# A change to a kernel

A Trainium2 kernel in raw Bass. Each change is traced through the code before it is run; then its result is given, and at the end why.

## The inputs

From the reference program:

~~~python
kernel_name = 'mk_conv_seq_d2_conv_nhwc512_r4_3c9ce2'
~~~

The reference program's inputs, by name, type and shape:

~~~text
x: float32 [4, 32, 32, 128]
L0_conv_attn_mask: float32 [16, 64, 64]
L0_conv_norm1_g: float32 [128]
L0_conv_norm1_b: float32 [128]
L0_conv_qkv_w: float32 [384, 128]
L0_conv_qkv_b: float32 [384]
L0_conv_proj_w: float32 [128, 128]
L0_conv_proj_b: float32 [128]
L0_conv_norm2_g: float32 [128]
L0_conv_norm2_b: float32 [128]
L0_conv_fc1_w: float32 [1024, 128]
L0_conv_fc1_b: float32 [1024]
L0_conv_fc2_w: float32 [128, 512]
L0_conv_fc2_b: float32 [128]
L1_conv_Wq: float32 [128, 16]
L1_conv_bq: float32 [16]
L1_conv_Wk: float32 [128, 16]
L1_conv_bk: float32 [16]
L1_conv_Wv: float32 [128, 128]
L1_conv_bv: float32 [128]
L1_conv_gamma: float32 [1]
~~~

## The kernel

This version passes the check below. Parts that the changes do not touch are left out, as marked.

~~~python
from contextlib import ExitStack
import concourse.bass as bass
import numpy as np
from concourse import mybir
F32 = mybir.dt.float32
F16 = mybir.dt.float16
BF16 = mybir.dt.bfloat16
ALU = mybir.AluOpType
ACT = mybir.ActivationFunctionType
AX = mybir.AxisListType
B, H, W, DIM = 4, 32, 32, 128
WIN, SHIFT = 8, 4
HEADS, HD = 16, 8
NWIN = (H // WIN) * (W // WIN)
WTOK = WIN * WIN
PAIRS = NWIN * B // 2
TOK = B * H * W
CHUNK = 512
CHUNKS = TOK // CHUNK
TPC = CHUNK // 128
HIDDEN = 4 * DIM
HBLK = HIDDEN // 128
CQK = DIM // 8
NB = H * W
BT = NB // 128
EPS = 1e-5
WSCALE = 64.0
MSCALE = 256.0
RSCALE = 1024.0
ROWS = 32
HP = HEADS // 2
MAXROW = 3 * HD
def at(start, size):
    return bass.ds(start, size)
def build(nc, t):
    ctx = ExitStack()
    with ctx:
        def sb(name, shape, dt=F32):
            return ctx.enter_context(nc.sbuf_tensor(name, shape, dt))
        def sem(name):
            return ctx.enter_context(nc.semaphore(name))
# ... lines 42 to 91 left out
        mask_f = until_mlp.enter_context(nc.sbuf_tensor("mask_f", [128, 2, NWIN, WTOK], F32))
        mask16 = until_mlp.enter_context(nc.sbuf_tensor("mask16", [128, 3, 2, NWIN, WTOK], BF16))
        xn_all = until_mlp.enter_context(nc.sbuf_tensor("xn_all", [128, PAIRS, 2, 128], F16))
        v_hi = until_mlp.enter_context(nc.sbuf_tensor("v_hi", [128, 2, HP, 2, 2, HD + 1], F16))
        v_lo = until_mlp.enter_context(nc.sbuf_tensor("v_lo", [128, 2, HP, 2, 2, HD + 1], F16))
        q_rows = until_mlp.enter_context(nc.sbuf_tensor("q_rows", [128, 2, HEADS, ROWS], F16))
        k_rows = until_mlp.enter_context(nc.sbuf_tensor("k_rows", [128, 2, HEADS, ROWS], F16))
        k_t = until_mlp.enter_context(nc.sbuf_tensor("k_t", [128, 2, 4, 4, 128], F16))
        ps = ctx.enter_context(nc.psum_tensor("ps", [128, 8, 512], F32))
# ... lines 101 to 162 left out
        def wait(eng, s, value):
            if not isinstance(value, int) or value > 0:
                eng.wait_ge(s, value)
        block = ctx.enter_context(nc.Block())
        REST = ((fc1_w, "fc1_w"), (fc1_b, "fc1_b"), (fc2_w, "fc2_w"), (ident, "ident"), (proj_b, "proj_b"),
                (cols, "cols"), (fg_w, "fg_w"), (fg_b, "fg_b"), (wv, "wv"), (ones, "ones"))
        REST_LOADS = 16 * len(REST)
# ... lines 170 to 192 left out
        AT_BANK, PRJ_BANK, YT_BANK, OUT_BANK = 4, 5, 0, 7
        GATE_BANK, UP_BANK = (1, 2), (3, 6)
        def in_range(c, lag):
            return not isinstance(c, int) or 0 <= c - lag < CHUNKS
        def mlp_pool(pool):
            def rstd_of(c, u):
# ... lines 199 to 206 left out
            def low_of_a(c, u):
                pool.wait_ge(a_hi, c + 1)
                wait(pool, a_turned, c - 1)
                pool.tensor_tensor(al[:, u].rearrange("p t d -> p (t d)"),
                                   a_all[:, at(c * TPC, TPC)].rearrange("p t e h d -> p (t e h d)"),
                                   ah[:, u].rearrange("p t d -> p (t d)"), ALU.subtract).then_inc(a_lo, 1)
            def low_of_y(c, u):
                pool.wait_ge(l2_hi, c + 1)
                wait(pool, l2_turned, c - 1)
                pool.tensor_tensor(yl[:, u, :], yn[:, u, :], yh[:, u, :], ALU.subtract).then_inc(l2_lo, 1)
            def residual(c, u):
                pool.wait_ge(rest_loaded, REST_LOADS)
                wait(pool, x1_ready, c - 1)
                pool.tensor_tensor(xb[:, u], x_all[:, at(c * TPC, TPC)],
                                   proj_b[:].unsqueeze(1).broadcast_to([128, TPC, DIM]), ALU.add).then_inc(xb_ready, 1)
            def body(c, u):
                if in_range(c, 0):
                    rstd_of(c, u)
                if in_range(c, -1):
                    low_of_a(c + 1, 1 - u)
                if in_range(c, 0):
                    low_of_y(c, u)
                if in_range(c, -1):
                    residual(c + 1, 1 - u)
# ... lines 231 to 243 left out
            def pads():
                pool.wait_ge(xb_ready, 3)
                for k, (rows, value) in enumerate(((f_rows[64:128], 0.0), (g_rows[64:128], 0.0), (mh[:], 0.0),
                                                   (g_rows[64:65], MSCALE), (g_rows[96:97], 1.0))):
                    wait(pool, pads_set, k)
                    pool.memset(rows, value).then_inc(pads_set, 1)
                pool.wait_ge(pads_set, 5)
            return body, early, pads
        def mlp_pe(pe):
            def fc1(b, v, k):
                if k == 0:
                    pe.wait_ge(l2_ready, b + 1)
                for block_, bank, done, used in ((HBLK + k, GATE_BANK[k % 2], gate_done, silu_done),
                                                 (k, UP_BANK[k % 2], up_done, h_done)):
                    wait(pe, used, b * HBLK + k - 1)
                    for n, (ws, ys) in enumerate(((0, 0), (1, 0), (0, 1))):
                        last = pe.matmul(ps[:, bank, :], fc1_w16[:, ws, 128 * block_:128 * block_ + 128],
                                         y_t[:, v, ys, :], start=(n == 0), stop=(n == 2))
                    last.then_inc(done, 1)
            def fc2(b, k):
                if k == 0:
                    wait(pe, x2_done, b)
                pe.wait_ge(h_done, b * HBLK + k + 1)
                pe.matmul(ps[:, OUT_BANK, :], fc2_ws[:, k, :], hid[:, k % 2, :], start=(k == 0), stop=False,
                          skip_group_check=True).then_inc(h_used, 1)
            def project(c, u):
                pe.wait_ge(at_ready, c + 1)
                wait(pe, x1_ready, c)
                for k in range(TPC):
                    for n, (xs, ws) in enumerate(((0, 0), (0, 1), (1, 0))):
                        last = pe.matmul(ps[:, PRJ_BANK, 128 * k:128 * k + 128], a_t[:, u, k, xs, :],
                                         proj_w16[:, ws, :], start=(k == 0 and n == 0), stop=(n == 2),
                                         skip_group_check=True)
                last.then_inc(prj_done, 1)
            def turn_a_waits(c):
                pe.wait_ge(a_lo, c + 1)
                wait(pe, at_ready, c)
            def turn_a(u):
                out = ps[:, AT_BANK, :].bitcast(F16).rearrange("p (t s q) -> p t s q", t=TPC, s=2)
                for s, src in enumerate((ah, al)):
                    for k in range(TPC):
                        for e in range(2):
                            for r in range(2):
                                rows = slice(64 * r, 64 * r + 64)
                                last = pe.transpose(out[rows, k, s, 64 * e:64 * e + 64],
                                                    src[rows, u, k, 64 * e:64 * e + 64], ident16[rows, rows])
                last.then_inc(a_turned, 1)
            def turn_y(c, u):
                pe.wait_ge(l2_lo, c + 1)
                wait(pe, l2_ready, c)
                out = ps[:, YT_BANK, :].bitcast(F16).rearrange("p (s t q) -> p s t q", s=2, t=TPC)
                for s, src in enumerate((yh, yl)):
                    for k in range(TPC):
                        last = pe.transpose(out[:, s, k, :], src[:, u, 128 * k:128 * k + 128], ident16[:])
                last.then_inc(l2_turned, 1)
            def body(c, u):
                v = 1 - u
                if in_range(c, 0):
                    project(c, u)
                if in_range(c, 1):
                    for k in range(HBLK):
                        fc1(c - 1, v, k)
                        if 1 <= k < HBLK - 1:
                            fc2(c - 1, k - 1)
                if in_range(c, -1):
                    turn_a_waits(c + 1)
                if in_range(c, 1):
                    fc2(c - 1, HBLK - 2)
                if in_range(c, -1):
                    turn_a(v)
                if in_range(c, 0):
                    turn_y(c, u)
                if in_range(c, 1):
                    fc2(c - 1, HBLK - 1)
                    for k in range(TPC):
                        last = pe.matmul(ps[:, OUT_BANK, 128 * k:128 * k + 128], x1[:, v, k, :], ident[:],
                                         start=False, stop=True, skip_group_check=True)
                    last.then_inc(mlp_done, 1)
            def early(left):
# ... lines 323 to 332 left out
                if left == 0:
                    turn_y(0, 0)
                    turn_a_waits(1)
                    turn_a(1)
            return body, early
        def mlp_dve(dve):
            def hidden(b, k):
# ... lines 340 to 357 left out
            def statistics(c, u):
                dve.wait_ge(l2_stats, c * 2 + 1)
                dve.memset(wait_here[:], 0.0)
                for k in range(TPC):
                    last = dve.bn_aggr(mv2[:, u, k, :], stats2[:, u, k, :])
                last.then_inc(l2_stats, 1)
# ... lines 364 to 370 left out
            def turned_a(c, u):
                dve.wait_ge(a_turned, c + 1)
                wait(dve, prj_done, c - 1)
                dve.tensor_copy(a_t[:, u].rearrange("p t s q -> p (t s q)"), ps[:, AT_BANK, :].bitcast(F16))\
                    .then_inc(at_ready, 1)
            def turned_y(c, u):
                dve.wait_ge(l2_turned, c + 1)
                dve.tensor_copy(y_t[:, u].rearrange("p s q -> p (s q)"), ps[:, YT_BANK, :].bitcast(F16))\
                    .then_inc(l2_ready, 1)
            def body(c, u):
                if in_range(c, 0):
                    residual_sum(c, u)
                if in_range(c, 1):
                    hidden(c - 1, 0)
                if in_range(c, 0):
                    statistics(c, u)
                if in_range(c, 1):
                    hidden(c - 1, 1)
                if in_range(c, 0):
                    normalise(c, u)
                if in_range(c, 1):
                    hidden(c - 1, 2)
                    hidden(c - 1, 3)
                if in_range(c, -1):
                    turned_a(c + 1, 1 - u)
                if in_range(c, 0):
                    turned_y(c, u)
            def early(left):
# ... lines 399 to 412 left out
                if left == 0:
                    turned_y(0, 0)
                    turned_a(1, 1)
            return body, early
        def mlp_act(act):
            def gate(b, k):
                act.wait_ge(gate_done, b * HBLK + k + 1)
                wait(act, h_done, b * HBLK + k - 1)
                act.activation(sg[:, k % 2, :], ps[:, GATE_BANK[k % 2], :], ACT.Silu,
                               bias=fc1_bias[:, HBLK + k:HBLK + k + 1], scale=1.0 / WSCALE).then_inc(silu_done, 1)
            def high_of_a(c, u):
                act.wait_ge(norm_done, min(c * TPC + TPC, PAIRS) if isinstance(c, int) else PAIRS)
                wait(act, a_turned, c - 1)
                wait(act, a_lo, c - 1)
# ... lines 427 to 429 left out
            def high_of_y(c, u):
                act.wait_ge(l2_norm, c + 1)
                wait(act, l2_turned, c - 1)
                act.activation(yh[:, u, :], yn[:, u, :], ACT.Copy).then_inc(l2_hi, 1)
            def body(c, u):
                if in_range(c, 2):
                    act.wait_ge(mlp_done, c - 1)
                    act.activation(x2_all[:, :, at(c * 2 - 4, 2), :],
                                   ps[:, OUT_BANK, :].rearrange("p (w b q) -> p b w q", w=2, b=B),
                                   ACT.Identity, bias=cols[:, 0:1], scale=1.0).then_inc(x2_done, 1)
                if in_range(c, 1):
                    gate(c - 1, 0)
                    gate(c - 1, 1)
                if in_range(c, -1):
                    high_of_a(c + 1, 1 - u)
                if in_range(c, 1):
                    gate(c - 1, 2)
                if in_range(c, 0):
                    high_of_y(c, u)
                if in_range(c, 1):
                    gate(c - 1, 3)
            def early(left):
# ... lines 452 to 460 left out
                if left == 1:
                    high_of_a(1, 1)
                    high_of_y(0, 0)
                    act.activation(fc2_ws[:].rearrange("p k d -> p (k d)"), fc2_w[:].rearrange("p k d -> p (k d)"),
                                   ACT.Copy, scale=1.0 / WSCALE).then_inc(fc2_w_ready, 1)
            return body, early
        with ExitStack() as st:
            def tmp(name, shape, dt=F32):
                return st.enter_context(nc.sbuf_tensor(name, shape, dt))
# ... lines 470 to 496 left out
            FIRST, LAST = -2, PAIRS + 2
            LOOP_FROM, LOOP_TO = 4, PAIRS - 2
            EARLY = 3
            def nothing(c):
                pass
# ... lines 502 to 511 left out
            def first_steps(eng, body, norm=nothing, low=nothing, turn=nothing):
                peeled(body, norm, low, turn, range(FIRST, 0))
# ... lines 514 to 521 left out
            def steps(eng, body, mlp_early, **parts):
                first_steps(eng, body, **parts)
                other_steps(eng, body, mlp_early, **parts)
            def valid(n, lag):
                return not isinstance(n, int) or 0 <= n - lag < PAIRS
            def turned_keys(copy, u, groups):
                for j in groups:
                    rows = slice(ROWS * j, ROWS * j + ROWS)
                    last = copy(k_t[rows, u, j], t1_ps[rows, 1])
                return last
            ATTN = ((sel33, "sel33"), (rope, "rope"), (identb, "identb"), (proj_w, "proj_w"))
            @block.sync
            def _(sp):
                for c in range(CHUNKS):
                    sp.dma_start(x_all[:, TPC * c:TPC * c + TPC, :],
                                 t["x"][:, TPC * c:TPC * c + TPC, :]).then_inc(x_loaded[c], 16)
                for dst, name in REST:
                    sp.dma_start(dst[:], t[name]).then_inc(rest_loaded, 16)
            @block.tensor
            def _(pe):
                def ln_turn(c):
                    pe.wait_ge(ln_lo, c + 1)
                    wait(pe, ln_ready, c)
                    out = ps[:, PV_BANK, :].bitcast(F16).rearrange("p (t s q) -> p t s q", s=2, t=TPC)
                    for s, src in enumerate((xh, xl)):
                        for k in range(TPC):
                            last = pe.transpose(out[:, k, s, :], src[:, c % 2, 128 * k:128 * k + 128], ident16[:])
# ... lines 549 to 561 left out
                def project(out, i, cols):
                    for n, (xs, ws) in enumerate(((0, 0), (0, 1), (1, 0))):
                        pe.matmul(out, xn_all[:, at(i, 1), xs, :].rearrange("p a q -> p (a q)"),
                                  qkv_w16[:, ws, cols], start=(n == 0), stop=False, skip_group_check=True)
                    return pe.matmul(out, sel33[:], qkv_b16[:, cols], start=False, stop=True,
                                     skip_group_check=True)
                def scores(bank, left, right, w, side, parts):
                    for part in range(parts):
                        for b in range(2):
                            mm = mask16[:, part, side, at(w, 1), :].broadcast_to([128, 8, WTOK])
                            pe.matmul(ps[:, bank + b, :].rearrange("p (h k) -> p h k", h=8), identb[:], mm,
                                      start=(part == 0), stop=False, skip_group_check=True)
                    for h in range(HEADS):
                        for e in range(2):
                            last = pe.matmul(
                                ps[64 * e:64 * e + 64, bank + h // 8, WTOK * (h % 8):WTOK * (h % 8) + WTOK],
                                left(h, e), right(h, e), start=False, stop=True, skip_group_check=True)
                    return last
                def turn(out, rows):
                    for c in range(4):
                        last = pe.transpose(out[:, c, :], rows[:, 4 * c:4 * c + 4, :].rearrange("p h r -> p (h r)"),
                                            ident16[:])
                    return last
                def body(n, it, u, parts):
                    v = 1 - u
                    def queries(buf, par):
                        return lambda h, e: buf[:, par, h // 4, 64 * e:64 * e + 64]
                    def keys(par):
                        return lambda h, e: k_t[:, par, h % 4, h // 4, 64 * e:64 * e + 64]
                    if valid(n, -2):
                        wait(pe, rope_done, n + 2)
                        pe.wait_ge(ln_ready, (n + 2) // TPC + 1 if isinstance(n, int) and n < LOOP_FROM else CHUNKS)
                        project(qkv_ps[:, 0:2 * DIM], n + 2, slice(0, 2 * DIM)).then_inc(qk_done, 1)
                    if valid(n, 0):
                        wait(pe, kd_ready, n + 1)
                        wait(pe, ka_ready, n + 1)
                        wait(pe, max_done, n)
                        scores(S_BANK, queries(q_t, u), keys(u), it, 0, parts).then_inc(s_done, 1)
                    if valid(n, 1):
                        wait(pe, q2_ready, n)
                        wait(pe, exp_done, n - 1)
                        scores(ST_BANK, keys(v), queries(q_t2, v), it if u else it - 1, 1, parts).then_inc(st_done, 1)
                    if valid(n, -1):
                        wait(pe, lo_done, n + 2)
                        wait(pe, kd_ready, n + 1)
                        wait(pe, ka_ready, n + 1)
                        turn(t1_ps[:, 0], q_rows[:, v])
                        turn(t1_ps[:, 1], k_rows[:, v]).then_inc(t1_done, 1)
                    if valid(n, 3):
                        wait(pe, plo_done, n - 2)
                        wait(pe, norm_done, n - 3)
                        pe.wait_ge(ln_ready, CHUNKS)
                        for hp in range(HP):
                            out = pv_ps[:, hp].rearrange("p e r d -> p (e r d)")
                            for k, (p, w) in enumerate(((p_hi, v_hi), (p_hi, v_lo), (p_lo, v_hi))):
                                last = pe.matmul(out, p[:, v, 2 * hp:2 * hp + 2, :].rearrange("p h q -> p (h q)"),
                                                 w[:, v, hp].rearrange("p e r d -> p (e r d)"),
                                                 start=(k == 0 and hp == 0), stop=(k == 2), skip_group_check=True)
                        last.then_inc(pv_done, 1)
                    if valid(n, 1):
                        wait(pe, vlo_done, n - 1)
                        wait(pe, q2_ready, n)
                        project(v_ps, n - 1, slice(2 * DIM, 3 * DIM)).then_inc(v_done, 1)
                    if valid(n, 0):
                        wait(pe, mlo_done, n + 1)
                        wait(pe, q2_ready, n)
                        turn(t2_ps, q_rows[:, u]).then_inc(t2_done, 1)
# ... lines 629 to 638 left out
            def _(dve):
                for rows in (k_t, q_rows, k_rows):
                    dve.memset(rows[:].bitcast(F32), 0.0).then_inc(rows_set, 1)
                dve.wait_ge(rows_set, 3)
                dve.memset(k_rows[:, :, :, MAXROW:MAXROW + 2], MSCALE).then_inc(rows_set, 1)
# ... lines 644 to 690 left out
                def body(n, it, u):
                    v = 1 - u
                    if valid(n, -2):
                        dve.wait_ge(qk_done, n + 3)
                        wait(dve, r_done, n + 1)
                        x = qkv_ps[:, 0:2 * DIM].rearrange("p (a h d) -> p a h d", a=2, h=HEADS)
                        for dst, k in ((ta, 0), (tb, 1)):
                            last = dve.tensor_tensor(dst[:, u], x,
                                                     rope[:, k].unsqueeze(2).broadcast_to([128, 2, HEADS, HD]), ALU.mult)
                        last.then_inc(rope_done, 1)
                    if valid(n, 0):
                        dve.wait_ge(s_done, n + 1)
                        dve.tensor_reduce(mx[:, u, :], ps[:, S_BANK:S_BANK + 2, :].rearrange("p b (h k) -> p (b h) k", h=8),
                                          AX.X, ALU.max).then_inc(max_done, 1)
                        dve.wait_ge(max_done, n + 1)
                        hi = q_rows[:, u, :, MAXROW]
                        lo = q_rows[:, u, :, MAXROW + 1]
                        dve.tensor_scalar(hi, mx[:, u, :], -1.0 / MSCALE, None, ALU.mult).then_inc(mhi_done, 1)
                        dve.wait_ge(mhi_done, n + 1)
                        dve.scalar_tensor_tensor(out=lo, in0=mx[:, u, :], scalar=-1.0 / MSCALE, in1=hi,
                                                 op0=ALU.mult, op1=ALU.subtract).then_inc(mlo_done, 1)
                    if valid(n, 2):
                        dve.wait_ge(vhi_done, n - 1)
                        for e in range(2):
                            rows = slice(64 * e, 64 * e + 64)
                            last = dve.tensor_tensor(
                                v_lo[rows, u, :, e, :, 0:HD], v_ps[rows, :].rearrange("p (h r d) -> p h r d", r=2, d=HD),
                                v_hi[rows, u, :, e, :, 0:HD], ALU.subtract)
                        last.then_inc(vlo_done, 1)
                    if valid(n, -1):
                        dve.wait_ge(t1_done, n + 2)
                        dve.tensor_copy(q_t[:, v], t1_ps[:, 0]).then_inc(qt_ready, 1)
                        turned_keys(dve.tensor_copy, v, (0, 1)).then_inc(kd_ready, 1)
                    if valid(n, 3):
                        i = n - 3
                        dve.wait_ge(pv_done, n - 2)
                        for r in range(2):
                            rows = slice(64 * r, 64 * r + 64)
                            last = dve.reciprocal(rec[rows, v], pv_ps[rows, :, :, r, HD])
                        last.then_inc(rec_done, 1)
                        dve.wait_ge(rec_done, n - 2)
                        for r in range(2):
                            rows = slice(64 * r, 64 * r + 64)
                            last = dve.tensor_tensor(
                                a_all[rows, at(i, 1)].rearrange("p a e h d -> p h (a e) d"),
                                pv_ps[rows, :, :, r, 0:HD],
                                rec[rows, v].unsqueeze(3).broadcast_to([64, HP, 2, HD]), ALU.mult)
                        last.then_inc(norm_done, 1)
                steps(dve, body, mlp_dve(dve)[1], norm=norm)
            @block.scalar
            def _(act):
# ... lines 742 to 748 left out
                def copy(out, in_):
                    return act.activation(out, in_, ACT.Copy)
                def ln_hi_of(c):
                    act.wait_ge(ln_norm, c + 1)
                    if c >= 2:
                        act.wait_ge(ln_turned, c - 1)
                        act.wait_ge(ln_lo, c - 1)
                    copy(xh[:, c % 2, :], xn[:, c % 2, :]).then_inc(ln_hi, 1)
                def ln_turned_of(c):
                    act.wait_ge(ln_turned, c + 1)
                    copy(xn_all[:, TPC * c:TPC * c + TPC].rearrange("p t s q -> p (t s q)"),
                         ps[:, PV_BANK, :].bitcast(F16)).then_inc(ln_ready, 1)
# ... lines 761 to 783 left out
                def body(n, it, u):
                    v = 1 - u
                    if valid(n, 1):
                        act.wait_ge(st_done, n)
                        wait(act, plo_done, n - 2)
                        act.activation(e_buf[:, v], ps[:, ST_BANK:ST_BANK + 2, :].rearrange("p b (h q) -> p (b h) q", h=8),
                                       ACT.Exp).then_inc(exp_done, 1)
                    if valid(n, -1):
                        act.wait_ge(qt_ready, n + 2)
                        turned_keys(copy, v, (2, 3)).then_inc(ka_ready, 1)
                    if valid(n, 0):
                        act.wait_ge(t2_done, n + 1)
                        copy(q_t2[:, u], t2_ps).then_inc(q2_ready, 1)
                    if valid(n, 1):
                        act.wait_ge(v_done, n)
                        wait(act, pv_done, n - 2)
                        for e in range(2):
                            rows = slice(64 * e, 64 * e + 64)
                            last = copy(v_hi[rows, v, :, e, :, 0:HD],
                                        v_ps[rows, :].rearrange("p (h r d) -> p h r d", r=2, d=HD))
                        last.then_inc(vhi_done, 1)
                    if valid(n, -2):
                        act.wait_ge(r_done, n + 3)
                        copy(q_rows[:, u, :, 0:16].rearrange("p h (r d) -> p h r d", r=2),
                             rot[:, u, 0].unsqueeze(2).broadcast_to([128, HEADS, 2, HD]))
                        copy(k_rows[:, u].rearrange("p h (r d) -> p h r d", d=HD)[:, :, 0:3:2, :],
                             rot[:, u, 1].unsqueeze(2).broadcast_to([128, HEADS, 2, HD])).then_inc(hi_done, 1)
                    if valid(n, 1):
                        act.wait_ge(exp_done, n)
                        wait(act, pv_done, n - 2)
                        copy(p_hi[:, v], e_buf[:, v]).then_inc(phi_done, 1)
                steps(act, body, mlp_act(act)[1], norm=ln_hi_of, turn=ln_turned_of)
            @block.gpsimd
            def _(pool):
                for k, (part, value) in enumerate(((v_hi[:], 0.0), (v_lo[:], 0.0),
                                                   (v_hi[0:64, :, :, 0, :, HD:HD + 1], WSCALE),
                                                   (v_hi[64:128, :, :, 1, :, HD:HD + 1], WSCALE))):
# ... lines 821 to 833 left out
                def ln_lo_of(c):
                    pool.wait_ge(ln_hi, c + 1)
                    if c >= 2:
                        pool.wait_ge(ln_turned, c - 1)
                    pool.tensor_tensor(xl[:, c % 2, :], xn[:, c % 2, :], xh[:, c % 2, :], ALU.subtract)\
                        .then_inc(ln_lo, 1)
# ... lines 840 to 869 left out
                def body(n, it, u):
                    v = 1 - u
                    if valid(n, -1):
                        pool.wait_ge(hi_done, n + 2)
                        pool.tensor_tensor(q_rows[:, v, :, 16:24], rot[:, v, 0], q_rows[:, v, :, 0:8], ALU.subtract)
                        pool.memset(q_rows[:, v, :, MAXROW:MAXROW + 2], 0.0)
                        pool.tensor_tensor(k_rows[:, v, :, 8:16], rot[:, v, 1], k_rows[:, v, :, 0:8], ALU.subtract)\
                            .then_inc(lo_done, 1)
                    if valid(n, -2):
                        pool.wait_ge(rope_done, n + 3)
                        wait(pool, hi_done, n + 1)
                        pool.tensor_tensor(
                            rot[:, u].rearrange("p a h (s d) -> p (a h) s d", s=2),
                            ta[:, u].rearrange("p a h (s d) -> p (a h) s d", s=2),
                            tb[:, u].rearrange("p a h (s d) -> p (a h) s d", s=2)[:, :, ::-1, :], ALU.add)\
                            .then_inc(r_done, 1)
                    if valid(n, 2):
                        pool.wait_ge(phi_done, n - 1)
                        pool.tensor_tensor(p_lo[:, u], e_buf[:, u], p_hi[:, u], ALU.subtract).then_inc(plo_done, 1)
                steps(pool, body, mlp_pool(pool)[1], norm=norm, low=ln_lo_of)
        until_mlp.close()
        x2_all = sb("x2_all", [128, B, NWIN, WTOK])
        sg = sb("sg", [128, 2, CHUNK])
        hid = sb("hid", [128, 2, CHUNK])
        f_rows = sb("f_rows", [128, 2, NB], F16)
        g_rows = sb("g_rows", [128, 2, NB], F16)
        mh = sb("mh", [128, BT, 64], F16)
        def mlp_steps(eng, body, pads=lambda: None):
            body(1, 1)
            pads()
            with eng.Fori(1, CHUNKS // 2 - 1) as it:
                for u in range(2):
                    body(it * 2 + u, u)
            for c in range(CHUNKS - 2, CHUNKS + 2):
                body(c, c % 2)
        @block.gpsimd
        def _(pool):
            body, early, pads = mlp_pool(pool)
            mlp_steps(pool, body, pads)
        @block.tensor
        def _(pe):
            body, early = mlp_pe(pe)
            pe.wait_ge(fc1_w_lo, 1)
            pe.wait_ge(fc2_w_ready, 1)
            pe.wait_ge(fc1_b_ready, 2)
            mlp_steps(pe, body)
        @block.vector
        def _(dve):
            body, early = mlp_dve(dve)
            mlp_steps(dve, body)
        @block.scalar
        def _(act):
            body, early = mlp_act(act)
            act.wait_ge(fc1_b_ready, 2)
            mlp_steps(act, body)
        xg_done = sem("xg_done")
        fg_done = sem("fg_done")
        fg_hi = sem("fg_hi")
        fg_ready = sem("fg_ready")
        v4_done = sem("v4_done")
        v4_ready = sem("v4_ready")
        s4_done = sem("s4_done")
        max4_done = sem("max4_done")
        mh_tmp = sem("mh_tmp")
        mh_ready = sem("mh_ready")
        mq_ready = sem("mq_ready")
        mt_done = sem("mt_done")
        mrow_ready = sem("mrow_ready")
        st4_done = sem("st4_done")
        exp4_done = sem("exp4_done")
        eh_done = sem("eh_done")
        el_done = sem("el_done")
        v4_lo = sem("v4_lo")
        sum4_done = sem("sum4_done")
        pv4_done = sem("pv4_done")
        rrow_ready = sem("rrow_ready")
        rec4_done = sem("rec4_done")
        r_turned = sem("r_turned")
        div_done = sem("div_done")
        o_ready = sem("o_ready")
        stored = [sem(f"stored{u}") for u in range(2)]
        E_BUFS, H_BUFS = 4, 3
        VSCALE = 16.0
        with ExitStack() as st:
            def tmp(name, shape, dt=F32):
                return st.enter_context(nc.sbuf_tensor(name, shape, dt))
            xg = tmp("xg", [128, 2, NB])
            gbv = tmp("gbv", [128, 1])
            fg_bm = tmp("fg_bm", [64, 2])
            fgh = tmp("fgh", [64, 2, NB], F16)
            val = tmp("val", [128, 2, 2, BT, DIM], F16)
            mx = tmp("mx4", [128, BT])
            mq = tmp("mq", [128, BT])
            e4 = tmp("e4", [128, E_BUFS, NB])
            eh = tmp("eh", [128, H_BUFS, NB], F16)
            el = tmp("el", [128, H_BUFS, NB], F16)
            e_sum = tmp("e_sum", [128, 2, NB], F16)
            den = tmp("den", [128, 2, BT])
            r_rows = tmp("r_rows", [128, NB])
            gamma_s = tmp("gamma_s", [128, 1])
            rec4 = tmp("rec4", [128, BT])
            rh = tmp("rh", [128, 2, 2, BT], F16)
            o4 = tmp("o4", [128, 2, 512])
            ob = tmp("ob", [128, 2, NB])
            LAG = 2
            S4, AUX, ST4, PV4 = 0, 6, 2, 4
            S_PAIR = (S4, AUX)
            S_FIRST = (S4, PV4, AUX, ST4)
            def two(bank, rows=slice(0, 128)):
                return ps[rows, bank:bank + 2, :].rearrange("p a b -> p (a b)")
            def low_weights(eng, key):
                wait(eng, pv4_done, key - H_BUFS + 1)
                eng.tensor_tensor(el[:, key % H_BUFS, :], e4[:, key % E_BUFS, :], eh[:, key % H_BUFS, :],
                                  ALU.subtract).then_inc(el_done, 1)
            def output(eng, b, half, u, k):
                eng.wait_ge(xg_done, b + 1)
                eng.wait_ge(stored[u], half * 32 + 32)
                eng.wait_ge(div_done, b * 2 + k + 1)
                eng.tensor_tensor(ob[:, u, 512 * k:512 * k + 512], o4[:, k, :], xg[:, u, 512 * k:512 * k + 512],
                                  ALU.add).then_inc(o_ready, 1)
            def st_bank(n, nxt):
                return ST4 if nxt else (ST4, AUX)[n % 2]
            def s_bank(n, cur):
                return S_PAIR[n % 2] if cur else S_FIRST[n % 4]
            def steps(eng, body):
                for b in range(-1, B):
                    body(b, b // 2, b % 2, b >= 0, b + 1 < B)
            @block.tensor
            def _(pe):
                pe.wait_ge(pads_set, 5)
                pe.wait_ge(x2_done, CHUNKS)
                def tokens(b, first, count):
                    return x2_all[:, b].rearrange("p w q -> p (w q)")[:, first:first + count]
                def out4(b, u, m):
                    pe.wait_ge(el_done, b * BT + m + 1)
                    if m == 0:
                        wait(pe, div_done, b * 2)
                    for n, (part, weights) in enumerate(((0, eh), (1, eh), (0, el))):
                        for k in range(2):
                            last = pe.matmul(ps[:, PV4 + k, :], val[:, u, part, m, :],
                                             weights[:, (b * BT + m) % H_BUFS, 512 * k:512 * k + 512],
                                             start=(m == 0 and n == 0), stop=(m == BT - 1 and n == 2),
                                             skip_group_check=True)
                    last.then_inc(pv4_done, 1)
                def project_fg(k, bank, b):
                    for n in range(2):
                        last = pe.matmul(ps[0:64, bank + n, :], fg_w[:, k, :], tokens(b, 512 * n, 512),
                                         start=True, stop=True)
                    last.then_inc(fg_done, 1)
                def body(b, half, u, cur, nxt):
                    v = 1 - u
                    if nxt:
                        wait(pe, sum4_done, b * BT + BT - 1)
                        project_fg(0, S4, b + 1)
                    if cur:
                        pe.wait_ge(mh_ready, b * BT + BT)
                        pe.wait_ge(sum4_done, b * BT + BT)
                        for n in range(BT):
                            last = pe.matmul(ps[64:128, S4 + n // 4, 128 * (n % 4):128 * (n % 4) + 128], mh[:, n, :],
                                             ident16[:], start=(n % 4 == 0), stop=True, skip_group_check=True)
                        last.then_inc(mt_done, 1)
                    if nxt:
                        wait(pe, rrow_ready, b)
                        if b == 0:
                            pe.wait_ge(sum4_done, BT)
                        project_fg(1, ST4, b + 1)
                        wait(pe, sum4_done, b * BT + BT)
                        for n in range(BT):
                            last = pe.matmul(ps[:, AUX + n // 4, 128 * (n % 4):128 * (n % 4) + 128],
                                             tokens(b + 1, 128 * n, 128), wv[:], start=(n % 4 == 0), stop=True,
                                             skip_group_check=True)
                        last.then_inc(v4_done, 1)
                        pe.wait_ge(fg_ready, b * 2 + 4)
                    for n in range(BT):
                        if cur:
                            if n == 0:
                                pe.wait_ge(mrow_ready, b + 1)
                            wait(pe, exp4_done, b * BT + n - (0 if nxt or n == 0 else 1))
                            for k in range(2):
                                last = pe.matmul(ps[:, st_bank(n, nxt) + k, :], g_rows[:, u, 128 * n:128 * n + 128],
                                                 f_rows[:, u, 512 * k:512 * k + 512], start=True, stop=True)
                            last.then_inc(st4_done, 1)
                            if n >= LAG:
                                out4(b, u, n - LAG)
                        if nxt:
                            if n == 0:
                                pe.wait_ge(fg_ready, b * 2 + 4)
                            ahead = 2 if cur else 4
                            if s_bank(n, cur) == AUX and n < ahead:
                                pe.wait_ge(v4_lo, b + 2)
                            if n >= ahead:
                                pe.wait_ge(sum4_done, b * BT + BT + n - ahead + 1)
                            for m in range(2):
                                last = pe.matmul(ps[:, s_bank(n, cur) + m, :], f_rows[0:64, v, 128 * n:128 * n + 128],
                                                 g_rows[0:64, v, 512 * m:512 * m + 512], start=True, stop=True)
                            last.then_inc(s4_done, 1)
                    if cur:
                        for m in range(BT - LAG, BT - 1):
                            out4(b, u, m)
                        pe.wait_ge(rec4_done, b * 3 + 3)
                        pe.wait_ge(exp4_done, b * BT + BT)
                        for n in range(BT):
                            for k in range(2):
                                last = pe.matmul(ps[:, ST4 + n // 4, 128 * (n % 4):128 * (n % 4) + 128],
                                                 rh[:, u, k, n:n + 1].broadcast_to([128, 128]), ident16[:],
                                                 start=(n % 4 == 0 and k == 0), stop=(k == 1), skip_group_check=True)
                        last.then_inc(r_turned, 1)
                        out4(b, u, BT - 1)
                steps(pe, body)
            @block.vector
            def _(dve):
                dve.wait_ge(pads_set, 5)
                dve.tensor_tensor(gbv[:], cols[:, 1:2], cols[:, 2:3], ALU.mult).then_inc(pads_set, 1)
                dve.tensor_scalar(gamma_s[:], cols[:, 1:2], 1.0 / (RSCALE * VSCALE), None, ALU.mult).then_inc(pads_set, 1)
                dve.tensor_tensor(fg_bm[:], fg_b[:, 0:2], fg_b[:, 2:4], ALU.mult).then_inc(pads_set, 1)
                dve.wait_ge(pads_set, 8)
                def maximum_hi(tile, n):
                    dve.wait_ge(max4_done, tile + 1)
                    dve.tensor_scalar(mh[:, n, 0:1], mx[:, n:n + 1], 1.0 / MSCALE, None, ALU.mult).then_inc(mh_tmp, 1)
                def maximum_lo(tile, n):
                    dve.wait_ge(mh_tmp, tile + 1)
                    dve.scalar_tensor_tensor(out=mh[:, n, 32:33], in0=mh[:, n, 0:1], scalar=-MSCALE,
                                             in1=mx[:, n:n + 1], op0=ALU.mult, op1=ALU.add).then_inc(mh_ready, 1)
                def maximum_sum(tile, n):
                    dve.wait_ge(mh_ready, tile + 1)
                    dve.scalar_tensor_tensor(out=mq[:, n:n + 1], in0=mh[:, n, 0:1], scalar=MSCALE,
                                             in1=mh[:, n, 32:33], op0=ALU.mult, op1=ALU.add).then_inc(mq_ready, 1)
                def body(b, half, u, cur, nxt):
                    v = 1 - u
                    if cur:
                        dve.wait_ge(mt_done, b + 1)
                        dve.tensor_copy(f_rows[64:128, u, :], two(S4, slice(64, 128))).then_inc(mrow_ready, 1)
                    if nxt:
                        for k, (rows, bank) in enumerate(((f_rows, S4), (g_rows, ST4))):
                            dve.wait_ge(fg_hi, b * 2 + k + 3)
                            dve.scalar_tensor_tensor(out=rows[0:64, v, :], in0=two(bank, slice(0, 64)),
                                                     scalar=fg_b[:, k:k + 1], in1=fgh[:, k, :], op0=ALU.add,
                                                     op1=ALU.subtract).then_inc(fg_ready, 1)
                        dve.wait_ge(v4_ready, b + 2)
                        dve.scalar_tensor_tensor(out=val[:, v, 1].rearrange("p n d -> p (n d)"), in0=two(AUX),
                                                 scalar=VSCALE, in1=val[:, v, 0].rearrange("p n d -> p (n d)"),
                                                 op0=ALU.mult, op1=ALU.subtract).then_inc(v4_lo, 1)
                    for n in range(BT):
                        if cur:
                            key = b * BT + n
                            dve.wait_ge(exp4_done, key + 1)
                            wait(dve, pv4_done, key - H_BUFS + 1)
                            dve.tensor_copy(eh[:, key % H_BUFS, :], e4[:, n % E_BUFS, :]).then_inc(eh_done, 1)
                            if not nxt:
                                dve.wait_ge(eh_done, key + 1)
                                if n == 0:
                                    dve.wait_ge(el_done, key)
                                low_weights(dve, key)
                        if nxt:
                            tile = b * BT + BT + n
                            dve.wait_ge(s4_done, tile + 1)
                            dve.tensor_reduce(mx[:, n:n + 1], two(s_bank(n, cur)), AX.X, ALU.max, negate=True)\
                                .then_inc(max4_done, 1)
                            if not cur and n >= 1:
                                maximum_lo(tile - 1, n - 1)
                            maximum_hi(tile, n)
                            if not cur and n >= 1:
                                maximum_sum(tile - 1, n - 1)
                            if cur or n == BT - 1:
                                maximum_lo(tile, n)
                                maximum_sum(tile, n)
                    if cur:
                        dve.wait_ge(rrow_ready, b + 1)
                        wait(dve, o_ready, b * 2)
                        dve.wait_ge(pv4_done, b * BT + BT)
                        for k in range(2):
                            dve.tensor_tensor(o4[:, k, :], ps[:, PV4 + k, :], r_rows[:, 512 * k:512 * k + 512], ALU.mult)\
                                .then_inc(div_done, 1)
                            if not nxt:
                                output(dve, b, half, u, k)
                    if nxt:
                        dve.wait_ge(sum4_done, b * BT + 2 * BT)
                        dve.reciprocal(rec4[:], den[:, v, :]).then_inc(rec4_done, 1)
                        dve.wait_ge(rec4_done, b * 3 + 4)
                        dve.tensor_scalar(rh[:, v, 0, :], rec4[:], RSCALE, None, ALU.mult).then_inc(rec4_done, 1)
                        dve.wait_ge(rec4_done, b * 3 + 5)
                        dve.scalar_tensor_tensor(out=rh[:, v, 1, :], in0=rec4[:], scalar=RSCALE, in1=rh[:, v, 0, :],
                                                 op0=ALU.mult, op1=ALU.subtract).then_inc(rec4_done, 1)
                steps(dve, body)
            @block.scalar
            def _(act):
                act.wait_ge(pads_set, 8)
                def body(b, half, u, cur, nxt):
                    v = 1 - u
                    if nxt:
                        for k, bank in enumerate((S4, ST4)):
                            act.wait_ge(fg_done, b * 2 + k + 3)
                            wait(act, fg_ready, b * 2 + 2)
                            act.activation(fgh[:, k, :], two(bank, slice(0, 64)), ACT.Identity,
                                           bias=fg_bm[:, k:k + 1], scale=fg_b[:, 2 + k:3 + k]).then_inc(fg_hi, 1)
                        act.wait_ge(v4_done, b + 2)
                        act.activation(val[:, v, 0].rearrange("p n d -> p (n d)"), two(AUX), ACT.Copy, scale=VSCALE)\
                            .then_inc(v4_ready, 1)
                    for m in range(BT + 1):
                        if cur and m < BT:
                            act.wait_ge(st4_done, b * BT + m + 1)
                            wait(act, el_done, b * BT + m - E_BUFS + 1)
                            act.activation(e4[:, m % E_BUFS, :], two(st_bank(m, nxt)), ACT.Exp).then_inc(exp4_done, 1)
                        if cur and m == 4:
                            act.activation(xg[:, u, :], x2_all[:, b].rearrange("p w q -> p (w q)"), ACT.Identity,
                                           bias=gbv[:], scale=1.0).then_inc(xg_done, 1)
                        if cur and m == BT:
                            act.wait_ge(r_turned, b + 1)
                            wait(act, div_done, b * 2)
                            act.activation(r_rows[:], two(ST4), ACT.Identity, bias=0.0, scale=gamma_s[:]).then_inc(rrow_ready, 1)
                        if nxt and m >= 1:
                            act.wait_ge(mq_ready, b * BT + BT + m)
                            wait(act, sum4_done, b * BT + BT + m - 2)
                            act.activation(e_sum[:, m % 2, :], two(s_bank(m - 1, cur)), ACT.Exp, bias=mq[:, m - 1:m],
                                           scale=1.0, accum_out=den[:, v, m - 1:m]).then_inc(sum4_done, 1)
                steps(act, body)
            @block.gpsimd
            def _(pool):
                def body(b, half, u, cur, nxt):
                    for m in range(BT):
                        if cur and nxt:
                            pool.wait_ge(eh_done, b * BT + m + 1)
                            low_weights(pool, b * BT + m)
                    if cur and nxt:
                        for k in range(2):
                            output(pool, b, half, u, k)
                steps(pool, body)
            @block.sync
            def _(sp):
                for u in range(2):
                    sp.sem_inc(stored[u], 32)
                def body(b, half, u, cur, nxt):
                    if cur:
                        for k in range(2):
                            sp.wait_ge(o_ready, b * 2 + k + 1)
                            sp.dma_start(t["out"][at(b, 1), :, 512 * k:512 * k + 512].rearrange("a p n -> (a p) n"),
                                         ob[:, u, 512 * k:512 * k + 512]).then_inc(stored[u], 16)
                steps(sp, body)
                for u in range(2):
                    sp.wait_ge(stored[u], 32 * (B // 2 + 1))
def _rope_tables():
    d1 = HD // 4
    inv = (10000.0 ** (-(np.arange(d1, dtype=np.float32) / d1))).astype(np.float32)
    pos = np.arange(WIN, dtype=np.float32)
    ang = pos[:, None] * inv
    rows = np.broadcast_to(ang[:, None, :], (WIN, WIN, d1)).reshape(WTOK, d1)
    cols = np.broadcast_to(ang[None, :, :], (WIN, WIN, d1)).reshape(WTOK, d1)
    a = np.concatenate([rows, cols], 1).astype(np.float32)
    cos, sin = np.cos(a), np.sin(a)
    c = np.concatenate([cos, cos], 1)
    s = np.concatenate([sin, -sin], 1)
    table = np.stack([c, s]) / WSCALE
    both = np.stack([table * HD ** -0.5, table], 2)
    both = np.concatenate([both, both], 1)
    return np.ascontiguousarray(both.transpose(1, 0, 2, 3)).astype(np.float32)
def kernel(**inputs):
    import concourse.bacc as bacc
    from concourse.bass_utils import run_bass_kernel_spmd
    def a(name):
        return np.asarray(inputs[name])
    def L0(name):
        return a("L0_conv_" + name)
    def L1(name):
        return a("L1_conv_" + name)
    x = np.roll(a("x"), (-SHIFT, -SHIFT), (1, 2))
    nh, nw = H // WIN, W // WIN
    x = x.reshape(B, nh, WIN, nw, WIN, DIM).transpose(1, 3, 0, 2, 4, 5).reshape(PAIRS, 2 * WTOK, DIM)
    ch = np.arange(DIM).reshape(HP, 2, HD).transpose(1, 0, 2).reshape(DIM)
    qkv_w, qkv_b = L0("qkv_w"), L0("qkv_b")
    proj = L0("proj_w")[:, ch].T
    mask = L0("attn_mask")
    both = np.stack([mask.transpose(1, 0, 2), mask.transpose(2, 0, 1)], 1)
    fc1_b = L0("fc1_b").reshape(2 * HBLK, 128).T
    zero = np.zeros(DIM, np.float32)
    lo_f = np.repeat(np.array([0, 0, 1, 1], np.float32), CQK)
    lo_g = np.repeat(np.array([0, 1, 0, 1], np.float32), CQK)
    sel = np.zeros((33, 128), np.float16)
    sel[0], sel[32] = 1, 1
    data = {
        "x": x.transpose(1, 0, 2),
        "qkv_w": qkv_w.T,
        "qkv_b": np.broadcast_to(qkv_b, (33, 3 * DIM)),
        "g1b1": np.stack([L0("norm1_g"), L0("norm1_b"), L0("norm2_g"), L0("norm2_b")], 1),
        "ident16": np.eye(128, dtype=np.float16),
        "ident": np.eye(128, dtype=np.float32),
        "sel33": sel,
        "rope": _rope_tables(),
        "mask": np.concatenate([both, both], 0),
        "identb": np.eye(128, dtype=np.float32).astype(mybir.dt.np(mybir.dt.bfloat16)),
        "proj_w": proj,
        "proj_b": np.broadcast_to(L0("proj_b"), (128, DIM)),
        "fc1_w": L0("fc1_w").T,
        "fc1_b": fc1_b,
        "fc2_w": L0("fc2_w").T.reshape(HBLK, 128, DIM).transpose(1, 0, 2),
        "cols": np.stack([L0("fc2_b"), np.broadcast_to(L1("gamma"), (DIM,)), L1("bv"), zero], 1),
        "fg_w": np.stack([np.tile(L1("Wq"), (1, 4)), np.tile(L1("Wk"), (1, 4))], 1),
        "fg_b": np.stack([np.tile(L1("bq"), 4), np.tile(L1("bk"), 4), lo_f, lo_g], 1),
        "wv": L1("Wv"),
        "ln_const": np.broadcast_to(np.array([-0.5, EPS, -1], np.float32)[:, None], (128, 3, TPC)),
        "ones": np.ones((128, 128), np.float32),
    }
    nc = bacc.Bacc("TRN2", target_bir_lowering=False, num_devices=1)
    arrays, t = {}, {}
    for name, v in data.items():
        v = np.ascontiguousarray(v)
        arrays["in_" + name] = v
        t[name] = nc.dram_tensor("in_" + name, v.shape, mybir.dt.from_np(v.dtype), kind="ExternalInput").ap()
    t["out"] = nc.dram_tensor("out", (B, DIM, NB), F32, kind="ExternalOutput").ap()
    build(nc, t)
    got = run_bass_kernel_spmd(nc, [arrays], core_ids=[0]).results[0]["out"]
    y = np.asarray(got).reshape(B, DIM, nh, nw, WIN, WIN).transpose(0, 2, 4, 3, 5, 1).reshape(B, H, W, DIM)
    return np.roll(y, (SHIFT, SHIFT), (1, 2))
~~~

## The check

Each version is built for the chip and then run in the instruction-level simulator with its race detector on. The run must end, and the outputs must be finite and agree with the reference within bounds. A version can fail by a data race, a semaphore race, a deadlock, NaN or inf, wrong values, a read of memory that it has not written, or a refusal by the build. The simulator fills memory that was never written with NaN and refuses most reads of bytes that still belong to an earlier tile.

## Change 1, to the kernel above

~~~diff
--- before.py
+++ after.py
@@ -989,6 +989,10 @@
                                   ALU.add).then_inc(o_ready, 1)
             def st_bank(n, nxt):
                 return ST4 if nxt else (ST4, AUX)[n % 2]
+            def g_bank(b):
+                return PV4 if b == 0 else ST4
+            def last_use(b, bank):
+                return BT - 4 + S_FIRST.index(bank) + 1 if b == 0 else BT - 1 + S_PAIR.index(bank)
             def s_bank(n, cur):
                 return S_PAIR[n % 2] if cur else S_FIRST[n % 4]
             def steps(eng, body):
@@ -1019,11 +1023,10 @@
                 def body(b, half, u, cur, nxt):
                     v = 1 - u
                     if nxt:
-                        wait(pe, sum4_done, b * BT + BT - 1)
+                        wait(pe, sum4_done, b * BT + last_use(b, S4))
                         project_fg(0, S4, b + 1)
                     if cur:
                         pe.wait_ge(mh_ready, b * BT + BT)
-                        pe.wait_ge(sum4_done, b * BT + BT)
                         for n in range(BT):
                             last = pe.matmul(ps[64:128, S4 + n // 4, 128 * (n % 4):128 * (n % 4) + 128], mh[:, n, :],
                                              ident16[:], start=(n % 4 == 0), stop=True, skip_group_check=True)
@@ -1031,9 +1034,9 @@
                     if nxt:
                         wait(pe, rrow_ready, b)
                         if b == 0:
-                            pe.wait_ge(sum4_done, BT)
-                        project_fg(1, ST4, b + 1)
-                        wait(pe, sum4_done, b * BT + BT)
+                            pe.wait_ge(sum4_done, last_use(b, PV4))
+                        project_fg(1, g_bank(b), b + 1)
+                        wait(pe, sum4_done, b * BT + last_use(b, AUX))
                         for n in range(BT):
                             last = pe.matmul(ps[:, AUX + n // 4, 128 * (n % 4):128 * (n % 4) + 128],
                                              tokens(b + 1, 128 * n, 128), wv[:], start=(n % 4 == 0), stop=True,
@@ -1044,6 +1047,7 @@
                         if cur:
                             if n == 0:
                                 pe.wait_ge(mrow_ready, b + 1)
+                                pe.wait_ge(sum4_done, b * BT + BT)
                             wait(pe, exp4_done, b * BT + n - (0 if nxt or n == 0 else 1))
                             for k in range(2):
                                 last = pe.matmul(ps[:, st_bank(n, nxt) + k, :], g_rows[:, u, 128 * n:128 * n + 128],
@@ -1100,7 +1104,7 @@
                         dve.wait_ge(mt_done, b + 1)
                         dve.tensor_copy(f_rows[64:128, u, :], two(S4, slice(64, 128))).then_inc(mrow_ready, 1)
                     if nxt:
-                        for k, (rows, bank) in enumerate(((f_rows, S4), (g_rows, ST4))):
+                        for k, (rows, bank) in enumerate(((f_rows, S4), (g_rows, g_bank(b)))):
                             dve.wait_ge(fg_hi, b * 2 + k + 3)
                             dve.scalar_tensor_tensor(out=rows[0:64, v, :], in0=two(bank, slice(0, 64)),
                                                      scalar=fg_b[:, k:k + 1], in1=fgh[:, k, :], op0=ALU.add,
@@ -1157,7 +1161,7 @@
                 def body(b, half, u, cur, nxt):
                     v = 1 - u
                     if nxt:
-                        for k, bank in enumerate((S4, ST4)):
+                        for k, bank in enumerate((S4, g_bank(b))):
                             act.wait_ge(fg_done, b * 2 + k + 3)
                             wait(act, fg_ready, b * 2 + 2)
                             act.activation(fgh[:, k, :], two(bank, slice(0, 64)), ACT.Identity,
~~~

### Trace

1. Hunks in order.
 - Helpers: `g_bank(b)` gives PV4 (banks 4,5) for b == 0, else ST4 (2,3). `last_use(b, bank)` gives a tile count.
 - PE, S4 projection: the wait on `sum4_done` becomes `b * BT + last_use(b, S4)`, under `if nxt`.
 - PE, `mh` turn into `ps[64:128, S4 ...]`: `pe.wait_ge(sum4_done, b * BT + BT)` is removed, under `if cur`.
 - PE, second projection: its bank becomes `g_bank(b)`, with a wait on `last_use(b, PV4)` at b == 0. The AUX wait becomes `last_use(b, AUX)`.
 - PE, score loop: at n == 0 `sum4_done >= b * BT + BT` is added.
 - DVE and ACT: the second `fg` read takes `g_bank(b)`.

2. Constants: NB = 1024, BT = 8, B = 4. `steps` runs b = -1..3. cur holds for b = 0..3, nxt for b = -1..2. `S_PAIR` = (0, 6); `S_FIRST` = (0, 4, 6, 2). ACT increments `sum4_done` once per tile, so body b brings it to b*8+16. Tile n of batch b is complete when the count is b*8+n+1.

3. Does `last_use` give the right counts at b = 0? Batch 0 was scored in body -1 with cur false, so tiles 4, 5, 6, 7 sit in S4, PV4, AUX, ST4. The results are S4: 8-4+0+1 = 5, PV4: 6, AUX: 7. Those counts mean that tiles 4, 5 and 6 have been read by ACT. ACT waited on `mq_ready`, which DVE raises after its reduce of the same tile, so the DVE reads are covered too. The counts are right.

4. At b = -1, S4 gives -8+7 = -1 and AUX gives -8+8 = 0. `wait` skips both, and nothing has used those banks in this phase. The earlier MLP's use of the banks is guarded by `pe.wait_ge(x2_done, CHUNKS)` and is unchanged. At b = 1 and 2 the batch used `S_PAIR`: tile 6 in S4, tile 7 in AUX. The counts are b*8+7 and b*8+8, as before the change.

5. Is the PV4 projection at b = 0 safe? `project_fg(1, g_bank(b), b + 1)` writes partitions 0-63 of banks 4,5 after `sum4_done >= 6`. `out4` has not run yet, so no attention accumulation is open there. ACT reads `two(bank, slice(0, 64))` after `fg_done >= 4`; DVE reads the same bank after `fg_hi`, then raises `fg_ready` to 4. PE executes `pe.wait_ge(fg_ready, b * 2 + 4)` before the tile loop, and the first `out4` comes at n = 2 with start=True over all quadrants. All three engines call `g_bank(b)` with the same b, so they agree. ACT and VectorE reads of fp32 PSUM are legal. Closed.

6. Does ST4 lose protection at b = 0? Tile 7 of batch 0 is in ST4. The first write to ST4 is now the score matmul at n = 0, behind the new `pe.wait_ge(sum4_done, b * BT + BT)` = 8. Closed by that line. For a deadlock, the wait for 8 at b = 0 needs only ACT's body -1, whose tiles were all issued by PE in body -1. For b = 3 it needs 32, reached by ACT in body 2 at m = 8, which waits on `r_turned` >= 3. PE raises that in body 2. No cycle.

7. Now the removed wait. Before the change, every cur body waited for all eight tiles before writing the `mh` rows into S4. What orders the write now?
 - b = 0: the S4 wait under `if nxt` demands 5, tile 4's read. Good.
 - b = 1, 2: the same wait demands b*8+7, tile 6's read. Good.
 - b = 3: nxt is false (3+1 < 4 fails), so `wait(pe, sum4_done, b * BT + last_use(b, S4))` is not issued. Only `pe.wait_ge(mh_ready, b * BT + BT)` = 32 remains. The new n == 0 wait comes after the eight `mh` matmuls.

8. Could another chain order it? The S4 read at stake is ACT's exp of batch 3, tile 6, in body 2 at m = 7: `act.activation(e_sum[:, m % 2, :], two(s_bank(m - 1, cur)), ...)` with `s_bank(6, True)` = S4. It covers all 128 partitions of banks 0,1 and raises `sum4_done` to 16+8+7 = 31.
 PE's last `sum4_done` wait in body 2 is at n = 7: b*8+8+7-2+1 = 30, tile 5. The tail waits are `rec4_done >= 9` (DVE, end of body 1), `exp4_done >= 24`, and `el_done` up to 24. ACT raises `exp4_done` to 24 at m = 7, before the tile 6 exp in the same pass, so that count does not cover it. The `el_done` increments come from the pool's `low_weights`, which waits on `eh_done` and `pv4_done` only.

9. Does `mh_ready >= 32` carry it through DVE? DVE raises 32 in `maximum_lo` of tile 31, in body 2 at n = 7. Its waits up to there in the n = 7 pass are `exp4_done >= 24`, `pv4_done >= 21`, `s4_done >= 32`, `max4_done` and `mh_tmp`. `s4_done` 32 follows only PE's wait for 30. The DVE waits on `sum4_done` and `rrow_ready` come later in body 2, after that increment. `mh_ready` therefore proves DVE's reduces, not ACT's exp.

10. So in body 3 PE may write `ps[64:128, S4 + n // 4, ...]` while ACT still reads the same partitions of banks 0,1 for tile 6. No semaphore orders the two. The Trainium skill's PSUM page says a TensorE write beside a ScalarE read in one bank and quadrant is a collision, and that colliding readers get wrong data. In likely timing PE has the `rh` matmuls and the last `out4` between `exp4_done` 24 and this write. ACT's exp of 1024 columns may finish first, but that is only timing.

11. Other places in body 3: `st_bank(1, False)` is AUX, last read as tile 7 (count 32), and the n = 0 wait covers it. DVE's copy of S4 rows 64-127 follows `mt_done`. The readers of `f_rows[64:128, u]` from batch 1 precede the turn on PE. These close.

12. Weighing: the bank choices and counts for b = -1..2 hold, and there is no hang, illegal operand or unwritten read. The single fault is at b = 3, where the wait under `if cur` now comes after the turn and the `sum4_done` wait ahead of the turn stands only under `if nxt`. Values probably come out right by timing, but the two accesses to S4 are unordered on every schedule. The forecast is that the race detector reports a data race on PSUM banks 0,1 between PE's `mh` turn and ACT's exp of tile 6.

Verdict before the run: it fails with a data race (chance of passing: 8 in 100).

### Result

The version failed with a data race.

~~~text
PsumBankConflict: PSUM bank conflict (core 0): PE WRITE(ps) and the earlier Activation READ(ps) both use PSUM bank 0, partitions 64-95, and nothing orders them: the earlier instruction is Activation instruction #452 and engine PE is only synchronized with Activation instructions through #451.
Prior Instruction I-6016 : ACT Activation wait:S[sum4_done]>=29 out=[dt.float16@e_sum_set+1024:[[2048, 128], [1, 1024]], dt.float32@den_set+14:[[16, 128], [1, 1]]] in=[dt.float32@ps_set:[[4096, 128], [1, 1024]], dt.float32@mq_set+6:[[8, 128], [1, 1]], 1, 0] func=ActivationFunctionType.Exp  update:S[sum4_done]++1
Current Instruction I-5244 :  PE Matmult wait:S[mh_ready]>=32 out=[dt.float32@ps_set+262144:[[4096, 64], [1, 128]]] in=[dt.float16@ident16_set:[[128, 128], [1, 128]], dt.float16@mh_set:[[512, 128], [1, 64]]] start_tensor_calc=True stop_tensor_calc=True tile_size=(128, 64) tile_position=(0, 64) 
~~~

## Trying a fix

Steps 7 to 10 found it: `mq_set+6` and `den_set+14` identify tile 6 in body 2, whose wait is 24 + 7 - 2 = 29, and the PE write waits only for `mh_ready` 32. A wait for 31 under `if cur` covers b = 3 too.

~~~diff
--- before.py
+++ after.py
@@ -1028,4 +1028,5 @@
                     if cur:
                         pe.wait_ge(mh_ready, b * BT + BT)
+                        pe.wait_ge(sum4_done, b * BT + last_use(b, S4))
                         for n in range(BT):
                             last = pe.matmul(ps[64:128, S4 + n // 4, 128 * (n % 4):128 * (n % 4) + 128], mh[:, n, :],
~~~

At b = 3 the new wait asks for 24 + 7 = 31, raised by the exp of tile 6 itself. At b = 0, 1 and 2 it repeats the wait already made before the S4 projection. ACT reaches 31 in body 2 without anything from PE's body 3, so no cycle arises. The later wait for 32 still covers ST4 and AUX. The remaining risk is another fault in the b = 0 use of PV4, which looks ordered. Chance of passing: 93 in 100.

The patched version passed the check.

The pass confirms that the added wait orders the turn at b = 3; the patched version was not run on a chip. The patch cures the fault. At b = 0, 1 and 2 it repeats an earlier PE wait, so it adds no order there, and at b = 3 it asks for 31 where the passing kernel asked for 32. The change is kept whole, though its hunks were run together and none is proven alone.

## Why change 1 failed

The Trainium skill's PSUM page gives the rule: accesses of two engines to one bank and quadrant must be ordered. Before the change `pe.wait_ge(sum4_done, b * BT + BT)` under `if cur` did this in every body with a turn. On a chip, the page says, overlapping accesses raise `PSUM_COLLISION` and mostly corrupt the read; whether these two overlap in time was not run.

The trace in hindsight. Step 7 decided it, and steps 8 and 9 ruled out the other chains through `exp4_done`, `el_done` and `mh_ready`. Recounting gives the same figures, 31 for tile 6 and 30 for PE's last wait.

The run of the failing version bore out the forecast of step 12. The pass of the patched version agrees with the closings of steps 3 to 6 and 11 in the simulator. The timing remarks in steps 10 and 12, that the exp may finish first and that values probably come out right, were guesses and were not run. The cause and the patch rest on printed lines; what step 4 says of the earlier MLP's banks rests partly on left-out lines, such as the body of `hidden`.

To carry over. When a wait is removed because an earlier one on the same engine covers it, check the guards of both on every trip, the first and last included. Here the covering wait stood under `if nxt`, while the write it had to protect stood under `if cur`.
